# Transformer layers with self-attention, cross-attention and a mixture-of-experts feed-forward

A Trainium2 kernel in raw Bass, and a series of changes to it. Each change is traced through the code, then its result is given.

The kernel runs in phases over 8 batches of 256 tokens of width 128: norms, projections, self-attention, cross-attention over 1601 context rows, output projections and experts. In `phase_self`, 32 units of two head pairs pass through a pipeline. The tensor engine writes grains into three `GRAIN` banks, the vector engine reduces them to row maxima, gpsimd splits these into bf16 parts, and the parts are transposed through `PM` into rows of `QP`, so that the scores matmul subtracts the maximum before the scalar engine's exponential. Value products go through `k.PO` into `OT`, and once per batch the head sums are formed in `PM` and divided by the vector engine using the scratch `REC`. Each engine walks its own plan list, `phase_cross` does the same over 13 context tiles with a recorded three-bank ring, and counted semaphores order every reuse of a bank or buffer.

## The inputs

The reference program's inputs, by name, type and shape:

~~~text
x: float32 [8, 256, 128]
ctx_1024: float32 [8, 1601, 128]
mask_Bx1x1xS2_ff0: float32 [8, 1, 1, 1601]
L0_attn_Wq: float32 [128, 128]
L0_attn_Wk: float32 [128, 128]
L0_attn_Wv: float32 [128, 128]
L0_attn_Wo: float32 [128, 128]
L0_attn_rel_emb: float32 [32, 16]
L0_xattn_cq_w: float32 [128, 128]
L0_xattn_cq_b: float32 [128]
L0_xattn_ck_w: float32 [128, 128]
L0_xattn_ck_b: float32 [128]
L0_xattn_cv_w: float32 [128, 128]
L0_xattn_cv_b: float32 [128]
L0_xattn_co_w: float32 [128, 128]
L0_xattn_co_b: float32 [128]
L0_xattn_co_g: float32 [128]
L0_xattn_co_be: float32 [128]
L0_xattn_sq_w: float32 [128, 128]
L0_xattn_sq_b: float32 [128]
L0_xattn_sk_w: float32 [128, 128]
L0_xattn_sk_b: float32 [128]
L0_xattn_sv_w: float32 [128, 128]
L0_xattn_sv_b: float32 [128]
L0_xattn_so_w: float32 [128, 128]
L0_xattn_so_b: float32 [128]
L0_xattn_so_g: float32 [128]
L0_xattn_so_be: float32 [128]
L0_xattn_fi_w: float32 [128, 512]
L0_xattn_fi_b: float32 [512]
L0_xattn_fo_w: float32 [512, 128]
L0_xattn_fo_b: float32 [128]
L0_xattn_fo_g: float32 [128]
L0_xattn_fo_be: float32 [128]
L0_ffn_w_gate: float32 [128, 8]
L0_ffn_w_gate_up: float32 [8, 128, 1024]
L0_ffn_w_down: float32 [8, 512, 128]
~~~

## The kernel

This version passes the check below. Parts that the changes do not touch are left out, as marked.

~~~python
import numpy as np
import concourse.bass as bass
from concourse import mybir
from contextlib import ExitStack
F32 = mybir.dt.float32
F32R = mybir.dt.float32r
BF16 = mybir.dt.bfloat16
U32 = mybir.dt.uint32
ALU = mybir.AluOpType
ACT = mybir.ActivationFunctionType
AX = mybir.AxisListType
B, S, D = 8, 256, 128
H, HD = 16, 8
NCTX = 1601
TOK = B * S
NT = TOK // 128
QT = S // 128
PAIRS = H // 2
TERMS_Q = (0, 0, 0, 1, 1, 2)
TERMS_K = (0, 1, 2, 0, 1, 0)
TROWS = 2 * HD
ROW_M, ROW_MASK = TROWS * len(TERMS_Q), TROWS * len(TERMS_Q) + 3
K_RUNS = ((0, 3), (3 * TROWS, 2), (5 * TROWS, 1))
ONES = float(np.array([0x3F803F80], np.uint32).view(np.float32)[0])
SCALE = float(HD) ** -0.5
FF = 512
FT = FF // 128
E = 8
EPS = 1e-5
NBUCKET = 32
NREL = 2 * S - 1
BW = S + 128
CTX_TILES = (NCTX + 127) // 128
LAST_BATCH = B - 1
MASK_COLS, MASK_REST = divmod(B * NCTX, 128)
# ... lines 36 to 49 left out
class Build:
# ... lines 51 to 55 left out
    def sb(self, name, shape, dt=F32, stack=None):
        self.names += 1
        return (stack or self.stack).enter_context(self.nc.sbuf_tensor(f"{name}_{self.names}", shape, dt))
    def sem(self, name, stack):
# ... lines 60 to 62 left out
        self.sems.append(self.nc.alloc_semaphore(f"{name}_{self.names}"))
# ... lines 64 to 68 left out
def allocate(k):
# ... lines 70 to 89 left out
    k.BANK = [k.stack.enter_context(nc.psum_tensor(f"bank{i}", [128, 512], F32)) for i in range(8)]
    k.RING = [bank[:, :] for bank in k.BANK]
    k.PO, k.PX = k.BANK[6], k.BANK[7]
    def dram(name, shape, dt):
        return nc.dram_tensor(name, shape, dt, kind="Internal")
# ... lines 95 to 100 left out
ROW = {n: i for i, n in enumerate(["cv_b", "co_b", "co_g", "co_be", "sv_b", "so_b", "so_g", "so_be",
                                   "fo_b", "fo_g", "fo_be"])}
COL = {"cq": 0, "ck": 1, "sq": 2, "sk": 3, "fi": 4}
WQ = {"A": 0, "C": 2, "S": 4}
# ... lines 105 to 144 left out
        def _(sp):
            sp.wait_ge(mask_cleared, 1)
            for dst, src in loads:
                sp.dma_start(dst, src).then_inc(loaded, 16)
            sp.wait_ge(dve, 9)
            sp.dma_start(k.dU.ap().rearrange("a h n -> h a n"), fu[:, :, :].bitcast(F32)).then_inc(stored, 16)
            sp.wait_ge(cleared_v, 1)
            sp.wait_ge(cleared_pool, 2)
            sp.dma_start(k.QP[ROW_MASK:ROW_MASK + 3, :, :, :].rearrange("r p s n -> r (p s) n").bitcast(F32),
                         zeros(k, [3, 2 * PAIRS], ones=True)).then_inc(stored, 16)
            sp.dma_start(k.KP[ROW_M:ROW_M + 3, :, :].bitcast(F32), zeros(k, [3, PAIRS], ones=True)).then_inc(stored, 16)
            sp.wait_ge(mask_split, 4)
            flat = k.dMask.ap()
            sp.dma_start(flat[:, 0:128 * MASK_COLS].rearrange("a (p n) -> p a n", p=128),
                         mparts[:, :, 0:MASK_COLS]).then_inc(stored, 16)
            sp.dma_start(flat[:, 128 * MASK_COLS:].unsqueeze(0), mparts[0:1, :, MASK_COLS:]).then_inc(stored, 16)
            sp.wait_ge(stored, 80)
        @block.gpsimd
        def _(pl):
            nc.gpsimd.memset(k.KP[96:128, :, :].bitcast(F32), 0.0).then_inc(cleared_pool, 1)
            pl.wait_ge(cleared_pool, 1)
            nc.gpsimd.memset(k.QP[:, 6:, :, :].bitcast(F32), 0.0).then_inc(cleared_pool, 1)
# ... lines 167 to 202 left out
        def _(pe):
            pe.wait_ge(loaded, n_loads)
            nc.tensor.matmul(k.RING[0][0:H, 0:NREL], emb[:, :], hot[:, :], start=True, stop=True).then_inc(table, 1)
            for i in range(4):
                last = nc.tensor.transpose(k.RING[2][:, 128 * i:128 * (i + 1)], raw[:, i, :], const[:, 0:128])
            last.then_inc(w_t, 1)
            pe.wait_ge(dve, 6)
            for i in range(8):
                last = nc.tensor.matmul(k.RING[3][:, i:i + 1], prow[0:1, i, :], const[0:1, 0:1],
                                        start=True, stop=True)
            last.then_inc(bias_t, 1)
def phase_norm(k, src, dst, then_transpose=True):
    nc = k.nc
    with ExitStack() as st:
# ... lines 217 to 222 left out
        NG = NT // 4
        block = st.enter_context(nc.Block())
        @block.vector
        def _(v):
            def statistics(g):
                for t in range(4 * g, 4 * g + 4):
                    nc.vector.bn_stats(k.STAT[:, t, :], src[:, t, :]).then_inc(stats, 1)
                for t in range(4 * g, 4 * g + 4):
                    v.wait_ge(stats, t + 1)
                    nc.vector.bn_aggr(k.MV[:, t, :], k.STAT[:, t, :]).then_inc(meanvar, 1)
            def variance(g):
                v.wait_ge(meanvar, 4 * (g + 1))
                nc.vector.tensor_scalar(k.RSTD[:, 4 * g:4 * g + 4], k.MV[:, 4 * g:4 * g + 4, 1], EPS, None,
                                        ALU.add).then_inc(eps_added, 1)
            statistics(0)
            variance(0)
            for g in range(NG):
                if g + 1 < NG:
                    statistics(g + 1)
                    variance(g + 1)
                v.wait_ge(rstd, g + 1)
                for t in range(4 * g, 4 * g + 4):
                    nc.vector.tensor_scalar(dst[:, t, :], src[:, t, :], k.MV[:, t, 0:1], k.RSTD[:, t:t + 1],
                                            ALU.subtract, ALU.mult).then_inc(normed, 1)
        @block.gpsimd
        def _(pl):
            for g in range(NG):
                four = slice(4 * g, 4 * g + 4)
                pl.wait_ge(eps_added, g + 1)
                nc.gpsimd.tensor_tensor(k.RSTD[:, four], k.RSTD[:, four], k.HALF[:, four], ALU.pow).then_inc(rstd, 1)
        @block.tensor
        def _(pe):
            for g in range(NT // 4):
                pe.wait_ge(normed, 4 * (g + 1))
                for j in range(4):
                    last = nc.tensor.transpose(k.RING[g][:, 128 * j:128 * (j + 1)], dst[:, 4 * g + j, :], k.ID[:, :])
                last.then_inc(turned, 1)
        @block.scalar
        def _(act):
            for g in range(NT // 4):
                act.wait_ge(turned, g + 1)
                nc.scalar.activation(k.XT[:, 512 * g:512 * (g + 1)], k.RING[g], ACT.Copy)
# ... lines 265 to 274 left out
def load_batch(k, sp, n, b, keys, sem):
    dQ, dK = (d[n].ap().rearrange("a s d p n -> (a s d) p n") for d in (k.dQ, k.dK))
    tokens = bass.ds(b * S, S)
    if keys:
        for r, parts in K_RUNS:
            sp.dma_start(k.KP[r:r + TROWS * parts, :, tokens], dK[0:TROWS * parts, :, tokens]).then_inc(sem, 16)
    for t, part in enumerate(TERMS_Q):
        for s in range(2):
            r, src = TROWS * t + HD * s, TROWS * part + HD * s
            sp.dma_start(k.QP[r:r + HD, :, s, tokens], dQ[src:src + HD, :, tokens]).then_inc(sem, 16)
def phase_projections(k, name, bq, bk, bv):
    nc = k.nc
    wq, n = WQ[name], {"A": 0, "S": 2}[name]
    items = [(what, c) for c in range(4) for what in "qk"]
    owner = [int(i in (2, 5)) for i in range(len(items))]
    turn = [owner[:i + 1].count(owner[i]) for i in range(len(items))]
    with ExitStack() as st:
        xf = k.sb("xf", [128, 4, 512], stack=st)
# ... lines 293 to 301 left out
        def _(pe):
            for i, (what, c) in enumerate(items):
                if i >= 4:
                    pe.wait_ge(copied, i - 3)
                nc.tensor.matmul(k.RING[4 + i % 4], k.WQK[:, wq + (what == "k"), :], k.XT[:, 512 * c:512 * (c + 1)],
                                 start=True, stop=True).then_inc(projected, 1)
            for g in range(NT // 4):
                for j in range(4):
                    t = 4 * g + j
                    last = nc.tensor.matmul(k.RING[g][:, 128 * j:128 * (j + 1)], k.XT[:, 128 * t:128 * (t + 1)],
                                            k.WVO[:, wq, :], start=True, stop=True)
                last.then_inc(v_ready, 1)
        @block.scalar
        def _(act):
            for i, (what, c) in enumerate(items):
                act.wait_ge(projected, i + 1)
                if i >= 4:
                    act.wait_ge(split[owner[i - 4]], 3 * turn[i - 4])
                bias = (bq if what == "q" else bk)
                for out in (xf[:, i % 4, :], parts[:, int(what == "k"), 0, 512 * c:512 * (c + 1)]):
                    last = nc.scalar.activation(out, k.RING[4 + i % 4], ACT.Identity,
                                                bias=k.COLS[:, bias:bias + 1] if bias is not None else 0.0,
                                                scale=SCALE if what == "q" else 1.0)
                last.then_inc(copied, 1)
            if bv is None:
                act.wait_ge(ones_set, 1)
            for g in range(NT // 4 if bv is None else 0):
                act.wait_ge(v_ready, g + 1)
                nc.scalar.copy(k.VPS[:, 4 * g:4 * g + 4, :, 0:HD],
                               k.RING[g].rearrange("p (t h d) -> p t h d", t=4, h=H))
        def split_items(eng, ns, which):
            for i, (what, c) in enumerate(items):
                if owner[i] == which:
                    eng.wait_ge(copied, i + 1)
                    split_lower(eng, ns, split[which], 3 * (turn[i] - 1),
                                [parts[:, int(what == "k"), a, 512 * c:512 * (c + 1)] for a in range(3)],
                                xf[:, i % 4, :])
        @block.vector
        def _(v):
            split_items(v, nc.vector, 0)
            if bv is not None:
                v.wait_ge(ones_set, 1)
            for t in range(NT if bv is not None else 0):
                v.wait_ge(v_ready, t // 4 + 1)
                nc.vector.tensor_tensor(k.VPS[:, t, :, 0:HD],
                                        k.RING[t // 4][:, 128 * (t % 4):128 * (t % 4 + 1)].rearrange("p (h d) -> p h d", h=H),
                                        k.ROWS[:, bv, :].rearrange("p (h d) -> p h d", h=H), ALU.add)
        @block.gpsimd
        def _(pl):
            nc.gpsimd.memset(k.VPS[:, :, :, :], 1.0).then_inc(ones_set, 1)
            split_items(pl, nc.gpsimd, 1)
        @block.sync
        def _(sp):
            made = 0
            if name == "S":
                sp.dma_start(k.QP[ROW_M:ROW_M + 3, :, :, :].rearrange("r p s n -> r (p s) n").bitcast(F32),
                         zeros(k, [3, 2 * PAIRS])).then_inc(stored, 16)
                made += 1
                sp.dma_start(k.KP[ROW_MASK:ROW_MASK + 3, :, :].bitcast(F32), zeros(k, [3, PAIRS])).then_inc(stored, 16)
                made += 1
            for i, (what, c) in enumerate(items):
                sp.wait_ge(split[owner[i]], 3 * turn[i])
                dram = (k.dQ if what == "q" else k.dK)[n].ap().rearrange("a s d p n -> (s d p) a n")
                sp.dma_start(dram[:, :, 512 * c:512 * (c + 1)], parts[:, int(what == "k"), :, 512 * c:512 * (c + 1)]
                             ).then_inc(stored if c else first_stored, 16)
                made += c > 0
                if i == 1:
                    sp.wait_ge(first_stored, 32)
                    load_batch(k, sp, n, 0, True, first_in)
            sp.wait_ge(stored, 16 * made)
            sp.wait_ge(first_in, 16 * (len(K_RUNS) + 2 * len(TERMS_Q)))
NTILES = CTX_TILES
def batch_of(g):
    return divmod(g, PAIRS)
def head_sums(k, bank, slot_of, b):
    for kind in range(2):
        for parity in range(2):
            for j in range(4):
                last = k.nc.tensor.matmul(bank[32 * j:32 * j + 32, S * kind:S * (kind + 1)], k.SEL[:, kind, parity, :],
                                          slot_of(PAIRS * b + 2 * j + parity), start=(parity == 0), stop=(parity == 1),
                                          skip_group_check=True)
    return last
def phase_self(k, name):
    nc = k.nc
    bias = name == "A"
    which = {"A": 0, "S": 2}[name]
    UNITS, PER_BATCH = B * PAIRS // 2, PAIRS // 2
    GRAIN, PM, SCORE = [k.BANK[0], k.BANK[1], k.PX], k.BANK[2], k.BANK[3:6]
    QK_LOADS = 16 * (2 * len(TERMS_Q) + len(K_RUNS))
    NO = 5
    pe_plan = [("s", 0, 1), ("g", 0, 3), ("s", 1, 1), ("g", 1, 3), ("s", 2, 1), ("g", 2, 3), ("s", 3, 1), ("g", 3, 3),
               ("m", 0, 2), ("c", 0, 0), ("v", 0, 0)]
    act_plan = [("s", 0, 1), ("o", 0, -1), ("s", 1, 1), ("s", 2, 1), ("m", 0, 2), ("s", 3, 1)]
    dve_plan = [("g", 0, 3), ("g", 1, 3), ("g", 2, 3), ("m", 0, 2), ("g", 3, 3), ("neg", 0, 3), ("c", 0, 0)]
    pool_plan = [("split", 0, 3)]
    def run(plan, actions):
        for step in range(-3, UNITS + 1):
            for what, i, ahead in plan:
                if what == "c":
                    if step > 0 and step % PER_BATCH == 0 and what in actions:
                        actions[what](step // PER_BATCH - 1, i)
                elif what in actions and 0 <= step + ahead < UNITS:
                    actions[what](step + ahead, i)
    with ExitStack() as st:
        xt = k.XT[:, :].rearrange("p (r n) -> p r n", r=4)
        if bias:
            y = k.Y[:, :, :].rearrange("p (r t) d -> p r (t d)", r=4)
            more = [k.LATE[:, 2 * S * i:2 * S * (i + 1)] for i in range(NO - 1)]
        else:
            y = k.sb("PT", [128, 4, 2 * S], stack=st)
            held = k.sb("OTS", [128, NO - 1, 2 * S], stack=st)
            more = [held[:, i, :] for i in range(NO - 1)]
        own = k.sb("OT", [128, 2 * S], stack=st)
        PT = [xt[:, i, :] for i in range(4)] + [y[:, i, :] for i in range(4)]
        OT = more + [own[:, :]]
        MG = k.sb("MG", [128, 3, 2, 2, QT], stack=st)
        MN = k.sb("MN", [128, 3, 2, 2, QT], stack=st)
        MP = k.sb("MP", [128, 3, 8, 3], BF16, stack=st)
        REC = k.LATE[:, 8 * S:9 * S] if bias else k.sb("REC", [128, S], stack=st)[:, :]
        ZERO = k.sb("ZERO", [128, 1], stack=st)
        TOUCH = k.sb("TOUCH", [1, 8], stack=st)
        JUNK = k.sb("JUNK", [128, 4, S], BF16, stack=st) if bias else None
        def sem(n):
            return k.sem(n, st)
        grain_made, grain_read, neg_ready, max_split = (sem(n) for n in
                                                        ("grain_made", "grain_read", "neg_ready", "max_split"))
        m_turned, m_rows, s_ready, exp_done = sem("m_turned"), sem("m_rows"), sem("s_ready"), sem("exp_done")
        pv_done, o_read, sums_turned = sem("pv_done"), sem("o_read"), sem("sums_turned")
        rec_done, sums_done, qk_in = sem("rec_done"), sem("sums_done"), sem("qk_in")
        psum_cleared, zero_made = sem("psum_cleared"), sem("zero_made")
        bias_in = [sem(f"bias_in{p}") for p in range(PAIRS)] if bias else None
        block = st.enter_context(nc.Block())
        def ot(g):
            return OT[(g // 2) % NO][:, S * (g % 2):S * (g % 2 + 1)]
        def copy_maxima(copy, eng, u):
            b, p = batch_of(2 * u)
            eng.wait_ge(m_turned, u + 1)
            copy(k.QP[ROW_M:ROW_M + 3, p:p + 2, :, b * S:(b + 1) * S],
                 PM[:, :].bitcast(BF16)[ROW_M:ROW_M + 3, :].rearrange("r (j s n) -> r j s n", j=2, s=2)
                 ).then_inc(m_rows, 1)
        @block.tensor
        def _(pe):
            def grain(u, i):
                n = 4 * u + i
                b, p = batch_of(2 * u + i // 2)
                if n >= 3:
                    pe.wait_ge(grain_read, n - 2)
                if b > 0 and p == 0 and i == 0:
                    pe.wait_ge(qk_in, QK_LOADS * b)
                for qt in range(QT):
                    last = nc.tensor.matmul(GRAIN[n % 3][:, S * qt:S * (qt + 1)],
                                            k.QP[:, p, i % 2, b * S + 128 * qt:b * S + 128 * (qt + 1)],
                                            k.KP[:, p, b * S:(b + 1) * S], start=True, stop=True)
                last.then_inc(grain_made, 1)
            def scores(u, i):
                n, t = 4 * u + i, i % 2
                b, p = batch_of(2 * u + i // 2)
                if bias and b == 0 and t == 0:
                    pe.wait_ge(bias_in[p], 32)
                if i == 0:
                    pe.wait_ge(m_rows, u + 1)
                if n >= 3:
                    pe.wait_ge(exp_done, n - 2)
                bank = SCORE[n % 3]
                a = b * S + 128 * t
                last = nc.tensor.matmul(bank[:, :], k.KP[:, p, a:a + 128], k.QP[:, p, :, b * S:(b + 1) * S],
                                        start=True, stop=not bias)
                for part in range(2 if bias else 0):
                    last = nc.tensor.matmul(bank[:, :], k.FLIP[:, :],
                                            k.U[:, part, 2 * p:2 * p + 2, 128 - 128 * t:128 - 128 * t + S].bitcast(F32R),
                                            start=False, stop=(part == 1))
                last.then_inc(s_ready, 1)
            def values(u, i):
                pe.wait_ge(exp_done, 4 * u + 4)
                if u == 0:
                    pe.wait_ge(psum_cleared, 1)
                else:
                    pe.wait_ge(o_read, u)
                for j in range(2):
                    b, p = batch_of(2 * u + j)
                    for t in range(QT):
                        for s in range(2):
                            c = 2 * t + s
                            last = nc.tensor.matmul(k.PO[32 * c:32 * c + HD + 1, S * j:S * (j + 1)],
                                                    k.VPS[:, QT * b + t, 2 * p + s, :],
                                                    PT[(4 * u + 2 * j + t) % 8][:, S * s:S * (s + 1)],
                                                    start=True, stop=True, skip_group_check=True)
                last.then_inc(pv_done, 1)
            def max_rows(u, i):
                pe.wait_ge(max_split, 4 * (u + 1))
                if u > 0:
                    pe.wait_ge(m_rows, u)
                if u > 2 and (u - 3) // PER_BATCH > 0:
                    pe.wait_ge(sums_done, (u - 3) // PER_BATCH)
                out = PM[:, :].bitcast(BF16)
                for j in range(8):
                    last = nc.tensor.transpose(out[ROW_M:ROW_M + 3, 128 * j:128 * (j + 1)], MP[:, u % 3, j, :],
                                               k.IDB[:, :])
                last.then_inc(m_turned, 1)
            def batch_sums(b, i):
                pe.wait_ge(o_read, PER_BATCH * (b + 1))
                pe.wait_ge(m_rows, min(PER_BATCH * (b + 1) + 3, UNITS))
                head_sums(k, PM, ot, b).then_inc(sums_turned, 1)
            run(pe_plan, {"s": scores, "g": grain, "m": max_rows, "v": values, "c": batch_sums})
        @block.scalar
        def _(act):
            def exponentials(u, i):
                n = 4 * u + i
                act.wait_ge(s_ready, n + 1)
                if u >= 2:
                    act.wait_ge(pv_done, u - 1)
                nc.scalar.activation(PT[n % 8], SCORE[n % 3][:, :], ACT.Exp).then_inc(exp_done, 1)
            def read_sums(u, i):
                act.wait_ge(pv_done, u + 1)
                if u >= NO:
                    act.wait_ge(sums_turned, (u - NO) // PER_BATCH + 1)
                nc.scalar.copy(OT[u % NO], k.PO[:, :]).then_inc(o_read, 1)
            actions = {"s": exponentials, "o": read_sums}
            if bias:
                actions["m"] = lambda u, i: copy_maxima(nc.scalar.copy, act, u)
            run(act_plan, actions)
        @block.vector
        def _(v):
            nc.vector.memset(k.PO[:, :], 0.0).then_inc(psum_cleared, 1)
            def maxima(u, i):
                n, j, s = 4 * u + i, i // 2, i % 2
                p = (2 * u + j) % PAIRS
                if bias and u < PER_BATCH and s == 0:
                    v.wait_ge(bias_in[p], 32)
                if i == 0 and u >= 3:
                    if bias:
                        v.wait_ge(neg_ready, u - 2)
                    else:
                        v.wait_ge(max_split, 4 * (u - 2))
                if bias and n >= 2:
                    v.wait_ge(grain_read, n - 1)
                v.wait_ge(grain_made, n + 1)
                bank = GRAIN[n % 3]
                if bias:
                    nc.vector.memset(TOUCH[0:1, n % 2:n % 2 + 1], 0.0)
                    for q in range(QT):
                        last = nc.vector.tensor_tensor_reduce(
                            out=JUNK[:, 2 * (n % 2) + q, :], in0=bank[:, S * q:S * (q + 1)],
                            in1=k.U[:, 0, 2 * p + s, 128 * q:128 * q + S][:, ::-1], scale=1.0, scalar=-3.0e38,
                            op0=ALU.add, op1=ALU.max, accum_out=MG[:, u % 3, j, s, q:q + 1])
                    last.then_inc(grain_read, 1)
                else:
                    nc.vector.tensor_reduce(MN[:, u % 3, j, s, :], bank[:, :].rearrange("p (q n) -> p q n", q=QT),
                                            AX.X, ALU.max, negate=True).then_inc(grain_read, 1)
            def negate(u, i):
                v.wait_ge(grain_read, 4 * u + 4)
                if u >= 3:
                    v.wait_ge(max_split, 4 * (u - 2))
                nc.vector.tensor_scalar(MN[:, u % 3, :, :, :], MG[:, u % 3, :, :, :], -1.0, None,
                                        ALU.mult).then_inc(neg_ready, 1)
            def divide(b, i):
                v.wait_ge(sums_turned, b + 1)
                nc.vector.reciprocal(REC, PM[:, S:2 * S]).then_inc(rec_done, 1)
                v.wait_ge(rec_done, b + 1)
                nc.vector.tensor_tensor(k.CAT[:, b * S:(b + 1) * S], PM[:, 0:S], REC,
                                        ALU.mult).then_inc(sums_done, 1)
            actions = {"g": maxima, "c": divide}
            if bias:
                actions["neg"] = negate
            else:
                actions["m"] = lambda u, i: copy_maxima(nc.vector.tensor_copy, v, u)
            run(dve_plan, actions)
        @block.gpsimd
        def _(pl):
            nc.gpsimd.memset(ZERO[:, :], 0.0).then_inc(zero_made, 1)
            pl.wait_ge(zero_made, 1)
            def copy(out, x):
                return nc.gpsimd.tensor_tensor(out, x, ZERO[:, :].broadcast_to(list(x.shape)), ALU.add)
            def split_maxima(u, i):
                if bias:
                    pl.wait_ge(neg_ready, u + 1)
                else:
                    pl.wait_ge(grain_read, 4 * u + 4)
                if u >= 3:
                    pl.wait_ge(m_turned, u - 2)
                x = MN[:, u % 3, :, :, :].rearrange("p j s q -> p (j s q)")
                parts = [MP[:, u % 3, :, a] for a in range(3)]
                copy(parts[0], x).then_inc(max_split, 1)
                pl.wait_ge(max_split, 4 * u + 1)
                nc.gpsimd.tensor_tensor(x, x, parts[0], ALU.subtract).then_inc(max_split, 1)
                pl.wait_ge(max_split, 4 * u + 2)
                copy(parts[1], x).then_inc(max_split, 1)
                pl.wait_ge(max_split, 4 * u + 3)
                nc.gpsimd.tensor_tensor(parts[2], x, parts[1], ALU.subtract).then_inc(max_split, 1)
            run(pool_plan, {"split": split_maxima})
        @block.sync
        def _(sp):
            if bias:
                for h in range(H):
                    src = bass.AP(tensor=k.dU.ap().tensor, offset=h * NREL, ap=[[1, 128], [H * NREL, 2], [1, BW]])
                    sp.dma_start(k.U[:, :, h, :], src).then_inc(bias_in[h // 2], 16)
            for b in range(1, B):
                if b > 1:
                    sp.wait_ge(qk_in, QK_LOADS * (b - 1))
                load_batch(k, sp, which, b, True, qk_in)
V_BURSTS = (range(0, 4), range(4, 8), range(8, NTILES))
def cross_plan(p):
    T, G, LEAD = NTILES, 16, 3
    rounds = {1: [("T", i, 0) for i in range(4)], 2: [("K", 0, 0), ("K", 1, 0)], 3: [("K", 2, 0), ("K", 3, 0)],
              4: [("V", 0, 0), ("V", 1, 0)], 5: [("V", 2, 0), ("V", 3, 0)]}.get(p, [])
    bursts = {tiles[-1]: i for i, tiles in enumerate(V_BURSTS)}
    plan = []
    for j in range(T):
        t = j + LEAD
        plan.append(("s", t % T, t // T))
        if j % 2 == 0 and 0 < j <= 2 * len(rounds):
            plan.append(rounds[j // 2 - 1])
        if j in bursts:
            if bursts[j] == 0:
                plan += [("m", 0, 1)] + [("c", 0, 0)] * (p == 0)
            plan.append(("v", bursts[j], 0))
        plan += [("g", g, 2) for g in range(G * j // T, G * (j + 1) // T)]
    return plan + [("o", 0, 0), ("neg", 0, 2), ("split", 0, 2)]
def vector_plan(p):
    plan = []
    for item in cross_plan(p):
        if item[0] in ("V", "c"):
            at = [i for i, x in enumerate(plan) if x[0] == "g"][-2:]
            plan.insert(at[0] if at else len(plan), item)
        else:
            plan.append(item)
    return plan
def cross_steps(actions, plan=cross_plan):
    for step in range(-2, B * PAIRS + 1):
        b, p = divmod(step, PAIRS)
        for what, i, ahead in plan(p):
            if what not in actions:
                continue
# ... lines 635 to 642 left out
def cross_ring():
    turns = [(what, 0, i) for what in "TKV" for i in range(4)]
    cross_steps({what: lambda unit, i, what=what: turns.append((what, unit, i)) for what in "smcTKV"})
    return turns
def phase_cross(k):
    nc = k.nc
    T, N, G = NTILES, NCTX, 16
    rows = [min(128, N - 128 * t) for t in range(T)]
    CW = (NCTX + 3) // 4
    chunks = [(c * CW, min(CW, N - c * CW)) for c in range(4)]
    grains = [(s, qt, a, w) for s in range(2) for qt in range(QT) for a, w in chunks]
    NV = len(V_BURSTS)
    burst_of = {t: i for i, tiles in enumerate(V_BURSTS) for t in tiles}
    NP, NO = 8, 10
    GRAIN, RING = k.BANK[0:4], [k.BANK[4], k.BANK[5], k.PX]
    NG = len(GRAIN)
    TURNS = cross_ring()
    turn = {x: n for n, x in enumerate(TURNS)}
    def bank_of(what, unit, i):
        return RING[turn[what, unit, i] % 3]
    fours = [list(range(t, min(t + 4, T))) for t in range(0, T, 4)]
    LOADS = 16 * (len(K_RUNS) + 1)
    Q_LOADS = 16 * 2 * len(TERMS_Q)
    with ExitStack() as st:
        VP = [k.sb(f"VP{i}", [128, T, H, HD + 1], stack=st) for i in range(2)]
        own = k.sb("PT", [128, NP - 2, 2 * S], stack=st)
        xt = k.XT[:, :].rearrange("p (r n) -> p r n", r=4)
        PT = [own[:, i, :] for i in range(NP - 2)] + [xt[:, 2, :], xt[:, 3, :]]
        KF = xt[:, 0:2, :]
        OT = k.sb("OT", [128, NO, S], stack=st)
        MG = k.sb("MG", [128, 4, 4, 4], stack=st)
        MN = k.sb("MN", [128, 4, 4], stack=st)
        MP = k.sb("MP", [128, 4, 4, 3], BF16, stack=st)
        REC = k.sb("REC", [128, S], stack=st)
        ZERO = k.sb("ZERO", [128, 1], stack=st)
        CN = k.sb("CN", [128, T, D], stack=st)
        CT = k.sb("CT", [128, T * 128], stack=st)
        KPARTS = k.sb("KPARTS", [128, 3, N], BF16, stack=st)
        QF = k.CAT[:, :].rearrange("p (c n) -> p c n", c=4)
        QPARTS = own[:, :, :].bitcast(BF16).rearrange("p r n -> p (r n)").rearrange("p (a n) -> p a n", a=3)
        def sem(n):
            return k.sem(n, st)
        m_ready, m_read = sem("m_ready"), sem("m_read")
        neg_ready, max_split, m_turned, m_rows = sem("neg_ready"), sem("max_split"), sem("m_turned"), sem("m_rows")
        s_ready, exp_done, pv_done = sem("s_ready"), sem("exp_done"), sem("pv_done")
        o_read, sums_turned, rec_done, sums_done = sem("o_read"), sem("sums_turned"), sem("rec_done"), sem("sums_done")
        qk_in, vp_set, zero_made, psum_cleared = sem("qk_in"), sem("vp_set"), sem("zero_made"), sem("psum_cleared")
        ctx_in, ctx_turned, ctx_t_taken = sem("ctx_in"), sem("ctx_turned"), sem("ctx_t_taken")
# ... lines 691 to 698 left out
        def _(pe):
            def take_bank(what, unit, i):
                n = turn[what, unit, i]
                if n >= 3:
                    old, a, j = TURNS[n - 3]
                    if old == "s":
                        pe.wait_ge(exp_done, T * a + j + 1)
                    elif old == "m":
                        pe.wait_ge(m_rows, a + 1)
                    elif old == "c":
                        pe.wait_ge(sums_done, a + 1)
                    elif old == "T":
                        pe.wait_ge(ctx_t_taken, 4 * a + j + 1)
                    elif old == "K":
                        pe.wait_ge(k_taken, 4 * a + j + 1)
                    else:
                        pe.wait_ge(v_taken, 4 * a + j + 1)
                return RING[n % 3]
            def grain(g, u):
                n = G * g + u
                b, p = batch_of(g)
                s, qt, a, w = grains[u]
                if n >= NG:
                    pe.wait_ge(m_read, n - NG + 1)
                if n == 0:
                    pe.wait_ge(maxima_zero, 16)
                    pe.wait_ge(q_taken, 4)
                if p == 0 and u == 0:
                    pe.wait_ge(qk_in, Q_LOADS * (b + 1))
                if u == 0:
                    pe.wait_ge(kp_in[p], LOADS * (b + 1))
                nc.tensor.matmul(GRAIN[n % NG][:, 0:w], k.QP[:, p, s, b * S + 128 * qt:b * S + 128 * (qt + 1)],
                                 k.KP[:, p, a:a + w], start=True, stop=True).then_inc(m_ready, 1)
            def scores(g, t):
                b, p = batch_of(g)
                if t == 0:
                    pe.wait_ge(m_rows, g + 1)
                bank = take_bank("s", g, t)
                nc.tensor.matmul(bank[0:rows[t], :], k.KP[:, p, 128 * t:128 * t + rows[t]],
                                 k.QP[:, p, :, b * S:(b + 1) * S], start=True, stop=True).then_inc(s_ready, 1)
            def values(g, i):
                b, p = batch_of(g)
                pe.wait_ge(exp_done, T * g + V_BURSTS[i][-1] + 1)
                if i == 0:
                    if g > 0:
                        pe.wait_ge(o_read, g)
                    if p == 0:
                        pe.wait_ge(v_taken, 4 * (b + 1))
                for t in V_BURSTS[i]:
                    for s in range(2):
                        spans = [(t % 2, 0, S)] if t < T - 1 else [(0, 0, S // 2), (1, S // 2, S // 2)]
                        for half, q, w in spans:
                            c = 2 * half + s
# ... lines 752 to 756 left out
            def max_rows(g, i):
                pe.wait_ge(max_split, 4 * (g + 1))
                out = take_bank("m", g, i)[:, :].bitcast(BF16)
                for j in range(4):
                    last = nc.tensor.transpose(out[ROW_M:ROW_M + 3, 128 * j:128 * (j + 1)], MP[:, g % 4, j, :],
                                               k.IDB[:, :])
                last.then_inc(m_turned, 1)
            def batch_sums(b, i):
                pe.wait_ge(o_read, PAIRS * (b + 1))
                head_sums(k, take_bank("c", b, i), lambda g: OT[:, g % NO, :], b).then_inc(sums_turned, 1)
            def turn_context(b, i):
                if i == 0:
                    pe.wait_ge(ctx_in, 32 * (b + 1))
                bank = take_bank("T", b, i)
                for j, t in enumerate(fours[i]):
                    m = rows[t]
                    last = nc.tensor.transpose(bank[:, 128 * j:128 * j + m], CN[0:m, t, :], k.ID[0:m, 0:m])
# ... lines 774 to 798 left out
        def _(act):
            def exponentials(g, t):
                n = T * g + t
                act.wait_ge(s_ready, n + 1)
                if n >= NP:
                    old, tile = divmod(n - NP, T)
                    act.wait_ge(pv_done, NV * old + burst_of[tile] + 1)
                nc.scalar.activation(PT[n % NP][0:rows[t], :], bank_of("s", g, t)[0:rows[t], :],
                                     ACT.Exp).then_inc(exp_done, 1)
            def place_maxima(g, i):
                b, p = batch_of(g)
                act.wait_ge(m_turned, g + 1)
                nc.scalar.copy(k.QP[ROW_M:ROW_M + 3, p, :, b * S:(b + 1) * S],
                               bank_of("m", g, i)[:, :].bitcast(BF16)[ROW_M:ROW_M + 3, 0:2 * S]
                               .rearrange("r (s n) -> r s n", s=2)).then_inc(m_rows, 1)
            def read_sums(g, i):
                act.wait_ge(pv_done, NV * (g + 1))
                if g >= NO:
                    act.wait_ge(sums_turned, (g - NO) // PAIRS + 1)
                nc.scalar.copy(OT[:, g % NO, :], k.PO[:, 0:S]).then_inc(o_read, 1)
            def take_turned(b, i):
# ... lines 820 to 844 left out
        def _(v):
# ... lines 846 to 860 left out
            def divide(b, i):
                bank = bank_of("c", b, i)
                v.wait_ge(sums_turned, b + 1)
                nc.vector.reciprocal(REC[:, :], bank[:, S:2 * S]).then_inc(rec_done, 1)
                v.wait_ge(rec_done, b + 1)
                nc.vector.tensor_tensor(k.CAT[:, b * S:(b + 1) * S], bank[:, 0:S], REC[:, :],
                                        ALU.mult).then_inc(sums_done, 1)
            def take_values(b, i):
                bank = bank_of("V", b, i)
# ... lines 870 to 981 left out
def phase_output(k, o_weight, o_bias, residual, gain, beta, ffn=False, late=False):
    nc = k.nc
    with ExitStack() as st:
        GE = k.sb("GE", [128, 2, FT, 512], stack=st) if ffn else None
        HS = k.sb("HS", [128, NT, D], stack=st)
# ... lines 987 to 990 left out
        NG = NT // 4
# ... lines 992 to 995 left out
            def _(sp):
                for e in range(2):
                    load_expert(k, sp, e, e, first_in)
                sp.dma_start(k.WG[:, :], k.ins["w_gate"]).then_inc(first_in, 16)
                sp.dma_start(k.IOTA[:, :], k.ins["iota"]).then_inc(first_in, 16)
                sp.wait_ge(first_in, 96)
        if late:
            @block.sync
            def _(sp):
                sp.dma_start(k.FI, k.ins["fi_w"]).then_inc(first_in, 16)
                sp.dma_start(k.FO, k.ins["fo_w"].rearrange("(f p) n -> p f n", p=128)).then_inc(first_in, 16)
                sp.dma_start(k.ROWS, k.ins["row_vectors"].unsqueeze(0).broadcast_to([128, len(ROW), D])
                             ).then_inc(first_in, 16)
                sp.wait_ge(first_in, 48)
# ... lines 1010 to 1046 left out
        def _(act):
            for g in range(NG if ffn else 0):
                if g >= 2:
                    act.wait_ge(projected, g - 1)
                for f in range(FT):
                    i = FT * g + f
                    act.wait_ge(ca_turned, i + 1)
                    nc.scalar.activation(GE[:, g % 2, f, :], k.RING[i % 4], ACT.Gelu,
                                         bias=k.COLS[:, COL["fi"] + f:COL["fi"] + f + 1]).then_inc(ca_taken, 1)
            if gain is not None:
                for g in range(NG):
                    act.wait_ge(turned, g + 1)
                    nc.scalar.copy(k.XT[:, 512 * g:512 * (g + 1)], k.RING[g])
        @block.vector
        def _(v):
            def join(g):
# ... lines 1063 to 1076 left out
                v.wait_ge(meanvar, 4 * (g + 1))
                nc.vector.tensor_scalar(k.RSTD[:, four], k.MV[:, four, 1], EPS, None, ALU.add).then_inc(eps_added, 1)
            def normalise(g):
                for t in range(4 * g, 4 * g + 4):
# ... lines 1081 to 1099 left out
        def _(pl):
            if gain is None:
                return
            if ffn:
                nc.gpsimd.memset(k.ZERO[:, :], 0.0).then_inc(zero_made, 1)
            for g in range(NG):
                four = slice(4 * g, 4 * g + 4)
                nc.gpsimd.tensor_tensor(HS[:, four, :], residual[:, four, :],
                                        k.ROWS[:, o_bias:o_bias + 1, :].broadcast_to([128, 4, D]),
                                        ALU.add).then_inc(biased, 1)
            for g in range(NG):
                four = slice(4 * g, 4 * g + 4)
                pl.wait_ge(eps_added, g + 1)
                nc.gpsimd.tensor_tensor(k.RSTD[:, four], k.RSTD[:, four], k.HALF[:, four], ALU.pow).then_inc(rstd, 1)
                if ffn and g == 0:
                    pl.wait_ge(zero_made, 1)
                    pl.wait_ge(first_in, 96)
                    split_expert(k, pl, 0, 0, first_split)
# ... lines 1118 to 1138 left out
def phase_experts(k):
    nc = k.nc
    CH = TOK // 512
    PER = CH * FT
    with ExitStack() as st:
        WG, WUP, WDP, IOTA = k.WG, k.WUP, k.WDP, k.IOTA
        XP = k.sb("XP", [128, 2, TOK], F32R, stack=st)
        GATE = k.sb("GATE", [128, 2, TOK], stack=st)
        GT = k.sb("GT", [E, TOK], stack=st)
        SI = k.sb("SI", [128, FT, 512], stack=st)
        AC = k.sb("AC", [128, FT, 512], stack=st)
        ACP = k.sb("ACP", [128, 2, 2, FT, 512], F32R, stack=st)
        TMP = k.sb("TMP", [128, 2, 512], stack=st)
        SUM = k.sb("SUM", [128, TOK], stack=st)
        LG = k.sb("LG", [128, NT, E], stack=st)
        TOP = k.sb("TOP", [128, NT, 8], stack=st)
        IDX = k.sb("IDX", [128, NT, 8], U32, stack=st)
        IDXF = k.sb("IDXF", [128, NT, 2], stack=st)
        ONE1 = k.sb("ONE1", [128, NT, E], stack=st)
        ONE2 = k.sb("ONE2", [128, NT, E], stack=st)
        MX = k.sb("MX", [128, NT], stack=st)
        DEN = k.sb("DEN", [128, NT], stack=st)
# ... lines 1161 to 1185 left out
        def _(sp):
            for slot in range(2):
                sp.sem_inc(w_in[slot], 32)
            def load_gates(e, slot):
                sp.dma_start(GATE[:, slot, :],
                             k.dG.ap()[bass.ds(e, 1), :].broadcast_to([128, TOK])).then_inc(gate_in[slot], 16)
            sp.wait_ge(gates_taken, CH)
            sp.dma_start(k.dG.ap(), GT[:, :]).then_inc(gates_stored, 16)
            sp.wait_ge(gates_stored, 16)
            load_gates(0, 0)
            load_gates(1, 1)
            with sp.Fori(0, E // 2 - 1) as i:
                for slot in range(2):
                    sp.wait_ge(w_split, i * 8 + 4 * (slot + 1))
                    load_expert(k, sp, i * 2 + (slot + 2), slot, w_in[slot])
                    sp.wait_ge(scaled, i * (2 * CH) + (CH * (slot + 1) + Z))
                    load_gates(i * 2 + (slot + 2), slot)
            out = k.out.rearrange("b (q p) d -> p (b q) d", p=128)
            for c in range(CH):
                sp.wait_ge(added, c + 1)
                sp.dma_start(out[:, 4 * c:4 * c + 4, :], k.X[:, 4 * c:4 * c + 4, :]).then_inc(out_done, 16)
            sp.wait_ge(out_done, 16 * CH)
# ... lines 1208 to 1420 left out
def kernel(**inputs):
# ... lines 1422 to 1428 left out
    for name, a in data.items():
        arrays[f"in_{name}"] = a
        ins[name] = nc.dram_tensor(f"in_{name}", a.shape, _mybir.dt.from_np(a.dtype), kind="ExternalInput").ap()
    out = nc.dram_tensor("out", (B, S, D), F32, kind="ExternalOutput").ap()
# ... lines 1433 to 1436 left out
~~~

## The check

Each version is built for the chip and then run in the instruction-level simulator with its race detector on. The run must end, and the outputs must be finite and agree with the reference within bounds. A version can fail by a data race (a PSUM bank conflict among them), a semaphore race, a deadlock, NaN or inf, wrong values, a read of memory that it has not written, or a refusal by the build. The simulator fills memory that was never written with NaN and refuses most reads of bytes that still belong to an earlier tile.

## Change 1, to the kernel above

~~~diff
--- before.py
+++ after.py
@@ -389,7 +389,7 @@
     GRAIN, PM, SCORE = [k.BANK[0], k.BANK[1], k.PX], k.BANK[2], k.BANK[3:6]
     QK_LOADS = 16 * (2 * len(TERMS_Q) + len(K_RUNS))
     NO = 5
-    pe_plan = [("s", 0, 1), ("g", 0, 3), ("s", 1, 1), ("g", 1, 3), ("s", 2, 1), ("g", 2, 3), ("s", 3, 1), ("g", 3, 3),
+    pe_plan = [("g", 0, 3), ("s", 0, 1), ("g", 1, 3), ("s", 1, 1), ("g", 2, 3), ("s", 2, 1), ("g", 3, 3), ("s", 3, 1),
                ("m", 0, 2), ("c", 0, 0), ("v", 0, 0)]
     act_plan = [("s", 0, 1), ("o", 0, -1), ("s", 1, 1), ("s", 2, 1), ("m", 0, 2), ("s", 3, 1)]
     dve_plan = [("g", 0, 3), ("g", 1, 3), ("g", 2, 3), ("m", 0, 2), ("g", 3, 3), ("neg", 0, 3), ("c", 0, 0)]
@@ -402,6 +402,11 @@
                         actions[what](step // PER_BATCH - 1, i)
                 elif what in actions and 0 <= step + ahead < UNITS:
                     actions[what](step + ahead, i)
+    turns = []
+    run(pe_plan, {"g": lambda u, i: turns.append(("g", 4 * u + i)), "c": lambda b, i: turns.append(("c", b))})
+    turn = {x: n for n, x in enumerate(turns)}
+    def grain_bank(what, n):
+        return GRAIN[turn[what, n] % 3]
     with ExitStack() as st:
         xt = k.XT[:, :].rearrange("p (r n) -> p r n", r=4)
         if bias:
@@ -441,15 +446,22 @@
                  ).then_inc(m_rows, 1)
         @block.tensor
         def _(pe):
+            def take_bank(what, n):
+                if turn[what, n] >= 3:
+                    old, m = turns[turn[what, n] - 3]
+                    if old == "g":
+                        pe.wait_ge(grain_read, m + 1)
+                    else:
+                        pe.wait_ge(sums_done, m + 1)
+                return grain_bank(what, n)
             def grain(u, i):
                 n = 4 * u + i
                 b, p = batch_of(2 * u + i // 2)
-                if n >= 3:
-                    pe.wait_ge(grain_read, n - 2)
+                bank = take_bank("g", n)
                 if b > 0 and p == 0 and i == 0:
                     pe.wait_ge(qk_in, QK_LOADS * b)
                 for qt in range(QT):
-                    last = nc.tensor.matmul(GRAIN[n % 3][:, S * qt:S * (qt + 1)],
+                    last = nc.tensor.matmul(bank[:, S * qt:S * (qt + 1)],
                                             k.QP[:, p, i % 2, b * S + 128 * qt:b * S + 128 * (qt + 1)],
                                             k.KP[:, p, b * S:(b + 1) * S], start=True, stop=True)
                 last.then_inc(grain_made, 1)
@@ -491,8 +503,6 @@
                 pe.wait_ge(max_split, 4 * (u + 1))
                 if u > 0:
                     pe.wait_ge(m_rows, u)
-                if u > 2 and (u - 3) // PER_BATCH > 0:
-                    pe.wait_ge(sums_done, (u - 3) // PER_BATCH)
                 out = PM[:, :].bitcast(BF16)
                 for j in range(8):
                     last = nc.tensor.transpose(out[ROW_M:ROW_M + 3, 128 * j:128 * (j + 1)], MP[:, u % 3, j, :],
@@ -500,8 +510,7 @@
                 last.then_inc(m_turned, 1)
             def batch_sums(b, i):
                 pe.wait_ge(o_read, PER_BATCH * (b + 1))
-                pe.wait_ge(m_rows, min(PER_BATCH * (b + 1) + 3, UNITS))
-                head_sums(k, PM, ot, b).then_inc(sums_turned, 1)
+                head_sums(k, take_bank("c", b), ot, b).then_inc(sums_turned, 1)
             run(pe_plan, {"s": scores, "g": grain, "m": max_rows, "v": values, "c": batch_sums})
         @block.scalar
         def _(act):
@@ -536,7 +545,7 @@
                 if bias and n >= 2:
                     v.wait_ge(grain_read, n - 1)
                 v.wait_ge(grain_made, n + 1)
-                bank = GRAIN[n % 3]
+                bank = grain_bank("g", n)
                 if bias:
                     nc.vector.memset(TOUCH[0:1, n % 2:n % 2 + 1], 0.0)
                     for q in range(QT):
@@ -555,10 +564,11 @@
                 nc.vector.tensor_scalar(MN[:, u % 3, :, :, :], MG[:, u % 3, :, :, :], -1.0, None,
                                         ALU.mult).then_inc(neg_ready, 1)
             def divide(b, i):
+                bank = grain_bank("c", b)
                 v.wait_ge(sums_turned, b + 1)
-                nc.vector.reciprocal(REC, PM[:, S:2 * S]).then_inc(rec_done, 1)
+                nc.vector.reciprocal(REC, bank[:, S:2 * S]).then_inc(rec_done, 1)
                 v.wait_ge(rec_done, b + 1)
-                nc.vector.tensor_tensor(k.CAT[:, b * S:(b + 1) * S], PM[:, 0:S], REC,
+                nc.vector.tensor_tensor(k.CAT[:, b * S:(b + 1) * S], bank[:, 0:S], REC,
                                         ALU.mult).then_inc(sums_done, 1)
             actions = {"g": maxima, "c": divide}
             if bias:
@@ -602,18 +612,20 @@
 V_BURSTS = (range(0, 4), range(4, 8), range(8, NTILES))
 def cross_plan(p):
     T, G, LEAD = NTILES, 16, 3
-    rounds = {1: [("T", i, 0) for i in range(4)], 2: [("K", 0, 0), ("K", 1, 0)], 3: [("K", 2, 0), ("K", 3, 0)],
-              4: [("V", 0, 0), ("V", 1, 0)], 5: [("V", 2, 0), ("V", 3, 0)]}.get(p, [])
+    what, i = ("T", "T", "K", "K", "V", "V", None, None)[p], 2 * (p % 2)
+    rounds = [(what, i, 0), (what, i + 1, 0)] if what else []
     bursts = {tiles[-1]: i for i, tiles in enumerate(V_BURSTS)}
     plan = []
     for j in range(T):
         t = j + LEAD
         plan.append(("s", t % T, t // T))
-        if j % 2 == 0 and 0 < j <= 2 * len(rounds):
-            plan.append(rounds[j // 2 - 1])
+        if j in (2, 5) and rounds:
+            plan.append(rounds[j // 4])
         if j in bursts:
-            if bursts[j] == 0:
-                plan += [("m", 0, 1)] + [("c", 0, 0)] * (p == 0)
+            if bursts[j] == 0 and p == 0:
+                plan.append(("c", 0, 0))
+            if bursts[j] == 1:
+                plan.append(("m", 0, 1))
             plan.append(("v", bursts[j], 0))
         plan += [("g", g, 2) for g in range(G * j // T, G * (j + 1) // T)]
     return plan + [("o", 0, 0), ("neg", 0, 2), ("split", 0, 2)]
~~~

The change puts the batch sums of `phase_self` into the three-bank `GRAIN` ring, issues each grain before the matching scores, and respaces the rounds and maxima in `cross_plan`. Two things are to be checked: whether each `reciprocal` in `divide` overwrites `REC` only after the previous batch's multiply has read it, and whether `max_rows` in `phase_cross` still precedes the scores that wait on `m_rows`.

In `divide`, the multiply reads `REC` and raises `sums_done`; the next batch's `reciprocal` overwrites `REC` after waiting only for `sums_turned`. The two are ordered if the tensor engine waits on `sums_done` before issuing those sums. For b up to 6, `batch_sums` has turn 17b + 32. For b up to 5, turn 17b + 35 is a grain, and `take_bank` makes it wait for `sums_done` b + 1, which covers batches 1 to 6.

Batch 6 has turn 134, after the last grain, 127. Batch 7 has turn 135 and inherits the bank of turn 132, grain 126, so it waits for `grain_read` 127. The removed wait in `max_rows` asked for `sums_done` 7 at u = 31; nothing replaces it. FIFO issue does not supply completion: the Trainium skill's page "VectorE: DVE Perf Modes" says the drain is no data-visibility fence.

In `phase_cross`, `m` for unit g + 1 sits at j = 7 and its first scores at j = 10, so that place holds. When `bias` is set, the vector plan holds nothing between batch 6's division and batch 7's, so batch 7's `reciprocal` overwrites `REC`, in `k.LATE`, unordered with batch 6's read.

Verdict: it fails with a data race.

Result: the version failed with a data race.

~~~text
RaceCondition: Single-core race (core 0)
WRITE(LATE_7) without proper synchronization with prior op READ(LATE_7) which is DVE instruction #787, but this WRITE is only synchronized with DVE instructions through #786.
Prior Instruction I-3555 : DVE TensorTensor wait:S[rec_done_77]>=7 out=[dt.float32@CAT_3_set+1536:[[2048, 128], [1, 256]]] in=[dt.float32@bank7_set:[[512, 128], [1, 256]], dt.float32@LATE_7_set+2048:[[2432, 128], [1, 256]]] op=AluOpType.mult  update:S[sums_done_78]++1
Current Instruction I-3557 : DVE Reciprocal wait:S[sums_turned_76]>=8 out=[dt.float32@LATE_7_set+2048:[[2432, 128], [1, 256]]] in=[dt.float32@bank0_set+256:[[512, 128], [1, 256]]]  update:S[rec_done_77]++1
~~~

## Change 2, to the kernel above

~~~diff
--- before.py
+++ after.py
@@ -389,7 +389,7 @@
     GRAIN, PM, SCORE = [k.BANK[0], k.BANK[1], k.PX], k.BANK[2], k.BANK[3:6]
     QK_LOADS = 16 * (2 * len(TERMS_Q) + len(K_RUNS))
     NO = 5
-    pe_plan = [("s", 0, 1), ("g", 0, 3), ("s", 1, 1), ("g", 1, 3), ("s", 2, 1), ("g", 2, 3), ("s", 3, 1), ("g", 3, 3),
+    pe_plan = [("g", 0, 3), ("s", 0, 1), ("g", 1, 3), ("s", 1, 1), ("g", 2, 3), ("s", 2, 1), ("g", 3, 3), ("s", 3, 1),
                ("m", 0, 2), ("c", 0, 0), ("v", 0, 0)]
     act_plan = [("s", 0, 1), ("o", 0, -1), ("s", 1, 1), ("s", 2, 1), ("m", 0, 2), ("s", 3, 1)]
     dve_plan = [("g", 0, 3), ("g", 1, 3), ("g", 2, 3), ("m", 0, 2), ("g", 3, 3), ("neg", 0, 3), ("c", 0, 0)]
@@ -402,6 +402,11 @@
                         actions[what](step // PER_BATCH - 1, i)
                 elif what in actions and 0 <= step + ahead < UNITS:
                     actions[what](step + ahead, i)
+    turns = []
+    run(pe_plan, {"g": lambda u, i: turns.append(("g", 4 * u + i)), "c": lambda b, i: turns.append(("c", b))})
+    turn = {x: n for n, x in enumerate(turns)}
+    def grain_bank(what, n):
+        return GRAIN[turn[what, n] % 3]
     with ExitStack() as st:
         xt = k.XT[:, :].rearrange("p (r n) -> p r n", r=4)
         if bias:
@@ -441,15 +446,22 @@
                  ).then_inc(m_rows, 1)
         @block.tensor
         def _(pe):
+            def take_bank(what, n):
+                if turn[what, n] >= 3:
+                    old, m = turns[turn[what, n] - 3]
+                    if old == "g":
+                        pe.wait_ge(grain_read, m + 1)
+                    else:
+                        pe.wait_ge(sums_done, m + 1)
+                return grain_bank(what, n)
             def grain(u, i):
                 n = 4 * u + i
                 b, p = batch_of(2 * u + i // 2)
-                if n >= 3:
-                    pe.wait_ge(grain_read, n - 2)
+                bank = take_bank("g", n)
                 if b > 0 and p == 0 and i == 0:
                     pe.wait_ge(qk_in, QK_LOADS * b)
                 for qt in range(QT):
-                    last = nc.tensor.matmul(GRAIN[n % 3][:, S * qt:S * (qt + 1)],
+                    last = nc.tensor.matmul(bank[:, S * qt:S * (qt + 1)],
                                             k.QP[:, p, i % 2, b * S + 128 * qt:b * S + 128 * (qt + 1)],
                                             k.KP[:, p, b * S:(b + 1) * S], start=True, stop=True)
                 last.then_inc(grain_made, 1)
@@ -491,8 +503,6 @@
                 pe.wait_ge(max_split, 4 * (u + 1))
                 if u > 0:
                     pe.wait_ge(m_rows, u)
-                if u > 2 and (u - 3) // PER_BATCH > 0:
-                    pe.wait_ge(sums_done, (u - 3) // PER_BATCH)
                 out = PM[:, :].bitcast(BF16)
                 for j in range(8):
                     last = nc.tensor.transpose(out[ROW_M:ROW_M + 3, 128 * j:128 * (j + 1)], MP[:, u % 3, j, :],
@@ -500,8 +510,7 @@
                 last.then_inc(m_turned, 1)
             def batch_sums(b, i):
                 pe.wait_ge(o_read, PER_BATCH * (b + 1))
-                pe.wait_ge(m_rows, min(PER_BATCH * (b + 1) + 3, UNITS))
-                head_sums(k, PM, ot, b).then_inc(sums_turned, 1)
+                head_sums(k, take_bank("c", b), ot, b).then_inc(sums_turned, 1)
             run(pe_plan, {"s": scores, "g": grain, "m": max_rows, "v": values, "c": batch_sums})
         @block.scalar
         def _(act):
@@ -536,7 +545,7 @@
                 if bias and n >= 2:
                     v.wait_ge(grain_read, n - 1)
                 v.wait_ge(grain_made, n + 1)
-                bank = GRAIN[n % 3]
+                bank = grain_bank("g", n)
                 if bias:
                     nc.vector.memset(TOUCH[0:1, n % 2:n % 2 + 1], 0.0)
                     for q in range(QT):
@@ -555,10 +564,13 @@
                 nc.vector.tensor_scalar(MN[:, u % 3, :, :, :], MG[:, u % 3, :, :, :], -1.0, None,
                                         ALU.mult).then_inc(neg_ready, 1)
             def divide(b, i):
+                bank = grain_bank("c", b)
                 v.wait_ge(sums_turned, b + 1)
-                nc.vector.reciprocal(REC, PM[:, S:2 * S]).then_inc(rec_done, 1)
+                if b > 0:
+                    v.wait_ge(sums_done, b)
+                nc.vector.reciprocal(REC, bank[:, S:2 * S]).then_inc(rec_done, 1)
                 v.wait_ge(rec_done, b + 1)
-                nc.vector.tensor_tensor(k.CAT[:, b * S:(b + 1) * S], PM[:, 0:S], REC,
+                nc.vector.tensor_tensor(k.CAT[:, b * S:(b + 1) * S], bank[:, 0:S], REC,
                                         ALU.mult).then_inc(sums_done, 1)
             actions = {"g": maxima, "c": divide}
             if bias:
~~~

The change moves the batch sums of `phase_self` from `PM` into the `GRAIN` ring, issues grains before scores, and makes `divide` wait on `sums_done`. Two things are to be checked: whether `take_bank` waits for the last reader of every bank it hands out, and whether every write of `REC`, the last batch's included, follows the previous batch's read of it.

`turns` lists 128 grains and 8 batch sums, and the bank is the turn modulo 3, so the entry three turns back is the previous holder. If that holder is grain m, `take_bank` waits for `grain_read` m + 1, raised by the vector engine's last read of it. If it is batch m's sums, the wait is `sums_done` m + 1, raised by the multiply, which itself waits on `rec_done` for the `reciprocal`.

Batch 0 has turn 32, so grain 34 at turn 35 waits for `sums_done` 1; batch 7 at turn 135 waits for `grain_read` 127, grain 126. Grain 34 belongs to step 5 and batch 0's sums to step 4; every holder stands earlier in `turns`, so no bank wait is for a holder still to be issued. Every bank is handed out after its readers. `PM` now holds maxima only, guarded by `pe.wait_ge(m_rows, u)`.

Each batch's multiply adds one to `sums_done`, and `v.wait_ge(sums_done, b)` stands before the `reciprocal` for every b > 0. Batch 7 waits for 7, the multiply of batch 6. That multiply is earlier on the same queue, so the wait ends and `REC` is free.

Verdict: it passes the check.

Result: the version passed the check.

## Change 3, on top of change 2

~~~diff
--- before.py
+++ after.py
@@ -614,18 +614,20 @@
 V_BURSTS = (range(0, 4), range(4, 8), range(8, NTILES))
 def cross_plan(p):
     T, G, LEAD = NTILES, 16, 3
-    rounds = {1: [("T", i, 0) for i in range(4)], 2: [("K", 0, 0), ("K", 1, 0)], 3: [("K", 2, 0), ("K", 3, 0)],
-              4: [("V", 0, 0), ("V", 1, 0)], 5: [("V", 2, 0), ("V", 3, 0)]}.get(p, [])
+    what, i = ("T", "T", "K", "K", "V", "V", None, None)[p], 2 * (p % 2)
+    rounds = [(what, i, 0), (what, i + 1, 0)] if what else []
     bursts = {tiles[-1]: i for i, tiles in enumerate(V_BURSTS)}
     plan = []
     for j in range(T):
         t = j + LEAD
         plan.append(("s", t % T, t // T))
-        if j % 2 == 0 and 0 < j <= 2 * len(rounds):
-            plan.append(rounds[j // 2 - 1])
+        if j in (2, 5) and rounds:
+            plan.append(rounds[j // 4])
         if j in bursts:
-            if bursts[j] == 0:
-                plan += [("m", 0, 1)] + [("c", 0, 0)] * (p == 0)
+            if bursts[j] == 0 and p == 0:
+                plan.append(("c", 0, 0))
+            if bursts[j] == 1:
+                plan.append(("m", 0, 1))
             plan.append(("v", bursts[j], 0))
         plan += [("g", g, 2) for g in range(G * j // T, G * (j + 1) // T)]
     return plan + [("o", 0, 0), ("neg", 0, 2), ("split", 0, 2)]
~~~

The change spreads the `T`, `K` and `V` rounds of `cross_plan` over six pairs, two per pair, and moves `m` to the second burst, directly ahead of it, while `c` stays at the first. Two things are to be checked: whether the context rounds starting at pair 0 find `CN` loaded and `CT` free, and whether `m_rows` can be raised before the next unit's first scores wait on it.

`rounds[j // 4]` is taken at j = 2 and j = 5, so the order stays `T`, `K`, `V`, in pairs 0-1, 2-3 and 4-5. `turn_context` carries its own `pe.wait_ge(ctx_in, 32 * (b + 1))` at i = 0, so the load guard of `CN` moves with the round. After a round at j = 5 the next turns are `s`, `s`, `m`, and the `m` takes that round's bank. In pair 5 this makes the tensor engine wait for `v_taken` 4a + 4, so the batch's last `V` product is finished before the next `T` in pair 0. In pair 1 it waits for `ctx_t_taken` 4a + 4 before any `K`. `CT` is full when used and free when refilled.

With T = 13 and LEAD = 3, scores of unit g + 1 start at j = 10, while its `max_rows` is at j = 7. It needs `max_split` 4(g + 2), planned at the end of step g - 1. The exponential of the j = 7 scores needs `pv_done` 3g + 1, from the burst at j = 3. Thus `m_rows` g + 2 depends on nothing issued after j = 7.

Verdict: it passes the check.

Result: the version passed the check.

## Change 4, to the kernel above

~~~diff
--- before.py
+++ after.py
@@ -599,7 +599,7 @@
                 if b > 1:
                     sp.wait_ge(qk_in, QK_LOADS * (b - 1))
                 load_batch(k, sp, which, b, True, qk_in)
-V_BURSTS = (range(0, 4), range(4, 8), range(8, NTILES))
+V_BURSTS = tuple(range(t, min(t + 2, NTILES)) for t in range(0, NTILES, 2))
 def cross_plan(p):
     T, G, LEAD = NTILES, 16, 3
     rounds = {1: [("T", i, 0) for i in range(4)], 2: [("K", 0, 0), ("K", 1, 0)], 3: [("K", 2, 0), ("K", 3, 0)],
~~~

The change cuts `V_BURSTS` from three bursts to seven of at most two tiles, which also moves `m` and `c` in `cross_plan` to an earlier tile. Two things are to be checked: whether the `pv_done` counts still guard each reuse of a `PT` slot and of `k.PO`, and whether `max_rows` and `batch_sums` can be satisfied at their new place without a cycle of waits.

With NTILES = 13 the seven bursts end at tiles 1, 3, 5, 7, 9, 11 and 12, and `NV` and `burst_of` are computed from them. Exponential n reuses the `PT` slot of tile n - 8 and waits for `pv_done` at `NV * old + burst_of[tile] + 1`, the burst holding that tile. Its scores stand at plan index j with t = j + 3, so from j = 5 the old tile is j - 5, whose burst ends by j - 4, and before that it belongs to the previous step; either way the burst is issued earlier. `read_sums` waits for 7(g + 1), and the next unit's first burst waits for `o_read` g + 1 before writing `k.PO`. Both reuses are guarded.

`m` and `c` now stand at j = 1. `max_rows` of unit g + 1 needs `max_split` 4(g + 2), whose `split` is planned at the end of step g - 1. `batch_sums` needs `o_read` 8(b + 1), from the `o` at the end of the previous step, after that unit's last burst.

`vector_plan` moves `c` ahead of the pair's first grain, but the tensor engine may run four grains ahead (`NG`), so it still reaches `c`. No wait points forward.

Verdict: it passes the check.

Result: the version passed the check.

## Change 5, to the kernel above

~~~diff
--- before.py
+++ after.py
@@ -389,7 +389,7 @@
     GRAIN, PM, SCORE = [k.BANK[0], k.BANK[1], k.PX], k.BANK[2], k.BANK[3:6]
     QK_LOADS = 16 * (2 * len(TERMS_Q) + len(K_RUNS))
     NO = 5
-    pe_plan = [("s", 0, 1), ("g", 0, 3), ("s", 1, 1), ("g", 1, 3), ("s", 2, 1), ("g", 2, 3), ("s", 3, 1), ("g", 3, 3),
+    pe_plan = [("g", 0, 3), ("s", 0, 1), ("g", 1, 3), ("s", 1, 1), ("g", 2, 3), ("s", 2, 1), ("g", 3, 3), ("s", 3, 1),
                ("m", 0, 2), ("c", 0, 0), ("v", 0, 0)]
     act_plan = [("s", 0, 1), ("o", 0, -1), ("s", 1, 1), ("s", 2, 1), ("m", 0, 2), ("s", 3, 1)]
     dve_plan = [("g", 0, 3), ("g", 1, 3), ("g", 2, 3), ("m", 0, 2), ("g", 3, 3), ("neg", 0, 3), ("c", 0, 0)]
~~~

The change reorders `pe_plan` in `phase_self` so that each grain is issued before the matching scores instead of after. Two things are to be checked: whether no wait on `grain_read` now placed ahead of the scores depends on work that the tensor engine issues later, and whether the `m_rows` and `sums_done` waits still keep the two uses of `PM` apart.

A grain n waits for `grain_read` n - 2, the read of grain n - 3. In step s the grains of unit u = s + 3 thus need grains 1, 2 and 3 of unit u - 1, and grain 0 of unit u for the last. The first three were issued in step s - 1. The vector engine's copy of maxima ahead of grain 3, when `bias` is off, needs `max_rows` of step s - 1. The read of grain 0 of unit u needs `neg_ready` or `max_split` through unit s, and any `divide` of step s - 1 uses sums already issued. No scores of step s appear, so the moved waits all end.

`m`, `c` and `v` remain last in each step. At step 4(b + 1), `max_rows` up to unit 4b + 6 has been issued, and `batch_sums` waits for `m_rows` 4b + 7, every copy out of `PM`; batch 7 waits for 32. The next `max_rows`, u = 4b + 7, waits for `sums_done` b + 1, the multiply that ends the reading of the sums. The two uses of `PM` alternate under these counts.

Verdict: it passes the check.

Result: the version passed the check.

## Change 6, on top of change 3

~~~diff
--- before.py
+++ after.py
@@ -389,7 +389,7 @@
     GRAIN, PM, SCORE = [k.BANK[0], k.BANK[1], k.PX], k.BANK[2], k.BANK[3:6]
     QK_LOADS = 16 * (2 * len(TERMS_Q) + len(K_RUNS))
     NO = 5
-    pe_plan = [("g", 0, 3), ("s", 0, 1), ("g", 1, 3), ("s", 1, 1), ("g", 2, 3), ("s", 2, 1), ("g", 3, 3), ("s", 3, 1),
+    pe_plan = [("s", 0, 1), ("g", 0, 3), ("s", 1, 1), ("g", 1, 3), ("s", 2, 1), ("g", 2, 3), ("s", 3, 1), ("g", 3, 3),
                ("m", 0, 2), ("c", 0, 0), ("v", 0, 0)]
     act_plan = [("s", 0, 1), ("o", 0, -1), ("s", 1, 1), ("s", 2, 1), ("m", 0, 2), ("s", 3, 1)]
     dve_plan = [("g", 0, 3), ("g", 1, 3), ("g", 2, 3), ("m", 0, 2), ("g", 3, 3), ("neg", 0, 3), ("c", 0, 0)]
~~~

The change restores the `pe_plan` order of `phase_self` in which scores precede grains, while batch sums stay in the `GRAIN` ring. Two things are to be checked: whether the `turns` recorded by `run` still match the order in which the tensor engine takes and the vector engine reads the banks, and whether the score waits on `m_rows` and `exp_done` need nothing issued after them.

The recording call passes only "g" and "c" actions to `run`, so scores entries add nothing to `turns`. Both orders of `pe_plan` list grains 0 to 3 and then `c` within a step, so batch 0 keeps turn 32 and batch 7 turn 135. The tensor engine executes the same list. `dve_plan` also takes the four grains in order with `c` after them, and `grain_bank` looks a bank up by grain or batch number, not by position. Writer and reader of each bank agree.

In step s the scores are those of unit s + 1. Their `m_rows` s + 2 comes from `max_rows` of step s - 1; the copy follows scalar work on scores 0 to 2 of that step, or vector work on its grains. That `max_rows` needs the maxima of unit s + 1, whose grains belong to step s - 2.

Scores n wait for `exp_done` n - 2, the exponential of scores n - 3. For i = 3 that is i = 0 of the same unit, already issued; its `pv_done` s needs `values` of unit s - 1, issued in step s - 1. Nothing later is required.

Verdict: it passes the check.

Result: the version passed the check.
